# A change to a kernel

A Trainium2 kernel in Tile for eight cores. Each change is traced through the code before it is run; then its result is given, and at the end why.

## The inputs

From the reference program:

~~~python
kernel_name = 'mk_seq_postln_d1_jaxref_r8_e239b9'
~~~

The reference program's inputs, by name, type and shape, before any split over the cores:

~~~text
L0_attn_x: bfloat16 [4, 1024, 128]
L0_attn_W_attn: bfloat16 [384, 128]
L0_attn_b_attn: bfloat16 [384]
L0_attn_W_proj: bfloat16 [128, 128]
L0_attn_b_proj: bfloat16 [128]
L0_ffn_Wr: bfloat16 [128, 8]
L0_ffn_br: bfloat16 [8]
L0_ffn_W1: bfloat16 [8, 128, 512]
L0_ffn_b1: bfloat16 [8, 512]
L0_ffn_W2: bfloat16 [8, 512, 128]
L0_ffn_b2: bfloat16 [8, 128]
~~~

## The kernel

This version passes the check below.

~~~python
import math
from contextlib import ExitStack
import ml_dtypes
import numpy as np
import concourse.bass as bass
import concourse.tile as tile
from concourse import mybir
from concourse.kernels.custom_comms.operand import get_peer_info
from concourse.libnrt import ArmIdentity
F32 = mybir.dt.float32
BF16 = mybir.dt.bfloat16
ALU = mybir.AluOpType
ACTF = mybir.ActivationFunctionType
ENG = mybir.EngineType
PSUM = bass.MemoryType.PSUM
T, C, NH, HD, E, H = 1024, 128, 16, 8, 8, 512
NM = 4
NKB = 8
def input_shard_spec():
    return {"L0_attn_x": (("core_a", "core_b"), None, None)}
def _tables():
    theta = 1.0 / 10000.0 ** (2.0 * np.arange(HD // 2, dtype=np.float32) / HD)
    seq = np.arange(1, T + 1, dtype=np.float32)
    ang = np.einsum("n,d->nd", seq, theta).astype(np.float32)
    ang = np.concatenate([ang, ang], axis=-1)
    f = (np.cos(ang) + np.sin(ang)).astype(np.float32)
    fk = np.tile(f.T, (NH, 1))
    fq = np.stack([fk[:, j::2] for j in range(2)])
    k = np.arange(128)[:, None]
    i = np.arange(64)[None, :]
    tri = np.stack([(2 * i + j >= k) for j in range(2)]).astype(np.float32)
    rmask = np.zeros((128, 4), np.float32)
    for p in range(128):
        rmask[p, (p // HD) % 4] = 1.0
    return (np.ascontiguousarray(fk), np.ascontiguousarray(fq), tri, rmask,
            np.eye(128, dtype=np.float32))
def phys_of_rank(arm, r):
    base = arm.logical - arm.logical % 8
    for k in range(128):
        a = ArmIdentity(k, n=128)
        if a.logical == base + r:
            return a.pa
    raise AssertionError
ORDER = (1, 3, 2, 0)
SENDS = ((1, 3), (2, 0))
def kernel(tc, ins, outs):
    nc = tc.nc
    x_in = ins["L0_attn_x"][0]
    out = outs[0]
    fk_np, fq_np, tri_np, rmask_np, id_np = _tables()
    fk_d = nc.inline_tensor(fk_np, name="fk_tab")
    fq_d = nc.inline_tensor(fq_np, name="fq_tab")
    tri_d = nc.inline_tensor(tri_np.astype(ml_dtypes.bfloat16), name="tri_tab")
    rmask_d = nc.inline_tensor(rmask_np, name="rmask_tab")
    id_d = nc.inline_tensor(id_np, name="id_tab")
    jv = nc.sync.snap(nc.sync.partition_id() & 1)
    with ExitStack() as ctx:
        P = lambda name, bufs=1, **kw: ctx.enter_context(tc.tile_pool(name=name, bufs=bufs, **kw))
        cst = P("cst")
        wk = P("wk", 4)
        pp = P("pp", 10)
        ps_s = P("ps_s", 2, space=PSUM)
        ps_a = P("ps_a", 1, space=PSUM)
        ps_m = P("ps_m", 1, space=PSUM)
        ps_h = P("ps_h", 2, space=PSUM)
        C1 = lambda shape, dt, name: cst.tile(shape, dt, name=name)
        xk = C1([128, NKB, C], BF16, "xk")
        wa = C1([128, 3, C], BF16, "wa")
        xq = C1([128, NM, C], BF16, "xq")
        idf = C1([128, 128], F32, "idf")
        fk = C1([128, T], F32, "fk")
        fq = C1([128, 512], F32, "fq")
        tri = C1([128, 64], BF16, "tri")
        ba = C1([128, 3], BF16, "ba")
        rmask = C1([128, 4], F32, "rmask")
        bv = C1([128, C], BF16, "bv")
        bp = C1([128, C], BF16, "bp")
        wp = C1([128, C], BF16, "wp")
        wr = C1([128, E], BF16, "wr")
        wr0 = C1([128, E], BF16, "wr0")
        w1 = C1([128, E, H], BF16, "w1")
        w1r = C1([128, E, H], BF16, "w1r")
        w2 = C1([128, E, 4, C], BF16, "w2")
        b2z = C1([128, E, C], BF16, "b2z")
        xv = x_in.rearrange("(m p two) c -> two p m c", two=2, p=128)
        nc.sync.dma_start(out=xk[:, 0:4, :], in_=x_in[0:512, :].rearrange("(k p) c -> p k c", p=128))
        nc.scalar.dma_start(out=wa[:], in_=ins["L0_attn_W_attn"].rearrange("(s o) c -> o s c", s=3))
        nc.sync.dma_start(out=xq[:], in_=xv[bass.ds(jv, 1)].squeeze(0))
        nc.scalar.dma_start(out=fk[:, 0:512], in_=fk_d[:, 0:512])
        nc.sync.dma_start(out=fq[:], in_=fq_d[bass.ds(jv, 1)].squeeze(0))
        nc.sync.dma_start(out=tri[:], in_=tri_d[bass.ds(jv, 1)].squeeze(0))
        nc.sync.dma_start(out=xk[:, 4:8, :], in_=x_in[512:1024, :].rearrange("(k p) c -> p k c", p=128))
        nc.sync.dma_start(out=fk[:, 512:1024], in_=fk_d[:, 512:1024])
        nc.sync.dma_start(out=wp[:], in_=ins["L0_attn_W_proj"][:, :])
        nc.sync.dma_start(out=idf[:], in_=id_d[:, :])
        nc.sync.dma_start(out=w1[0:127], in_=ins["L0_ffn_W1"][:, 0:127, :].rearrange("e d h -> d e h"))
        nc.sync.dma_start(out=w1r[:], in_=ins["L0_ffn_W1"][:, 127, :].partition_broadcast(128))
        nc.sync.dma_start(out=w1[127:128, :, :], in_=ins["L0_ffn_b1"].rearrange("e (o h) -> o e h", o=1))
        nc.sync.dma_start(out=w2[:], in_=ins["L0_ffn_W2"].rearrange("e (p c) d -> p e c d", c=4))
        idb = C1([128, 128], BF16, "idb")
        nc.gpsimd.memset(idb[:], 1.0)
        nc.gpsimd.affine_select(idb[:], idb[:], [[-1, 128]], ALU.is_equal, 0.0, base=0, channel_multiplier=1)
        with nc.allow_non_contiguous_dma("small bias columns"):
            nc.gpsimd.dma_start(out=ba[:], in_=ins["L0_attn_b_attn"].rearrange("(s o) -> o s", s=3))
        nc.gpsimd.dma_start(out=rmask[:], in_=rmask_d[:, :])
        nc.gpsimd.dma_start(out=bv[:], in_=ins["L0_attn_b_attn"][256:384].partition_broadcast(128))
        nc.gpsimd.dma_start(out=bp[:], in_=ins["L0_attn_b_proj"][:].partition_broadcast(128))
        nc.gpsimd.dma_start(out=wr[0:127], in_=ins["L0_ffn_Wr"][0:127, :])
        nc.gpsimd.dma_start(out=wr0[:], in_=ins["L0_ffn_Wr"][127, :].partition_broadcast(128))
        nc.gpsimd.dma_start(out=wr[127:128], in_=ins["L0_ffn_br"][:].rearrange("(o e) -> o e", o=1))
        vx = C1([128, NKB, NH, HD + 1], BF16, "vx")
        nc.vector.memset(vx[:], 1.0)
        pd = [[C1([128, 8, 128], BF16, f"pd{i}{g}") for g in range(2)] for i in range(2)]
        for t in pd[0] + pd[1]:
            nc.vector.memset(t[:], 0.0)
        x1b = [C1([128, C], BF16, f"x1b{m}") for m in range(NM)]
        x1T = [C1([128, C], F32, f"x1T{m}") for m in range(NM)]
        for t in x1b + x1T:
            nc.gpsimd.memset(t[:], 1.0)
        mhalf = C1([128, 1], F32, "mhalf")
        nc.gpsimd.memset(mhalf[:], -0.5)
        nc.gpsimd.memset(b2z[:], 0.0)
        nc.gpsimd.dma_start(out=b2z[127:128, :, :], in_=ins["L0_ffn_b2"].rearrange("e (o d) -> o e d", o=1))
        land = C1([128, 7, NM, C], BF16, "land")
        ob = C1([128, NM, C], BF16, "ob")
        baf = C1([128, 3], F32, "baf")
        wrf = C1([128, E], F32, "wrf")
        wT = C1([128, 3, C], BF16, "wT")
        wpT = C1([128, C], BF16, "wpT")
        xkT = C1([128, T], BF16, "xkT")
        xqT = C1([128, 512], BF16, "xqT")
        kT = C1([128, T], BF16, "kT")
        qT = C1([128, 512], BF16, "qT")
        qm = C1([128, NM, 4, 128], BF16, "qm")
        xr = C1([128, NM, C], F32, "xr")
        scale = 1.0 / math.sqrt(HD)
        def keys_T(a, eng):
            px = ps_h.tile([128, 512], BF16, name="px", tag="h")
            for q in range(4):
                nc.tensor.transpose(px[:, q * 128:(q + 1) * 128], xk[:, a * 4 + q, :], idb[:])
            eng(xkT[:, a * 512:(a + 1) * 512], px[:])
        def keys_K(a):
            pk = ps_h.tile([128, 512], F32, name="pk", tag="h")
            sl = slice(a * 512, (a + 1) * 512)
            nc.tensor.matmul(pk[:], wT[:, 1, :], xkT[:, sl], start=True, stop=True)
            nc.vector.scalar_tensor_tensor(kT[:, sl], pk[:], baf[:, 1:2], fk[:, sl], op0=ALU.add, op1=ALU.mult)
        def keys_V(a):
            pv = ps_h.tile([128, 4, C], F32, name="pv", tag="h")
            for q in range(4):
                nc.tensor.matmul(pv[:, q, :], xkT[:, (a * 4 + q) * 128:(a * 4 + q + 1) * 128], wT[:, 2, :], start=True, stop=True)
            nc.vector.tensor_tensor(
                vx[:, a * 4:(a + 1) * 4, :, 0:HD],
                pv[:].rearrange("p k (h d) -> p k h d", h=NH),
                bv[:].rearrange("p (h d) -> p h d", h=NH).unsqueeze(1).to_broadcast([128, 4, NH, HD]),
                op=ALU.add)
        def rest():
            keys_V(0)
            yield
            keys_T(1, nc.vector.tensor_copy)
            yield
            keys_K(1)
            yield
            keys_V(1)
            yield
            nc.gpsimd.tensor_tensor(xr[:], xq[:], bp[:].unsqueeze(1).to_broadcast([128, NM, C]), op=ALU.add)
            nc.gpsimd.tensor_tensor(wrf[0:127], wr[0:127], wr0[0:127], op=ALU.subtract)
            pt = ps_h.tile([128, C], BF16, name="ptp", tag="h")
            nc.tensor.transpose(pt[:], wp[:], idb[:])
            nc.vector.tensor_copy(wpT[:], pt[:])
            yield
            for e in range(E):
                nc.gpsimd.tensor_tensor(w1[0:127, e, :], w1[0:127, e, :], w1r[0:127, e, :], op=ALU.subtract)
                yield
        def rstd(mv):
            ve = wk.tile([128, 1], F32, name="ve")
            nc.gpsimd.tensor_scalar(ve[:], mv[:, 1:2], 1e-5, None, op0=ALU.add)
            rs = wk.tile([128, 1], F32, name="rs")
            nc.gpsimd.tensor_tensor(rs[:], ve[:], mhalf[:], op=ALU.pow)
            return rs
        def stats(z):
            st = wk.tile([128, 6], F32, name="st")
            nc.vector.bn_stats(st[:], z[:])
            mv = wk.tile([128, 2], F32, name="mv")
            nc.vector.bn_aggr(mv[:], st[:])
            return mv
        tail = [False]
        busy_mo = [None]
        def post(m, acc):
            rec = wk.tile([128, NH, 1], F32, name="rec")
            nc.vector.reciprocal(rec[:], acc[:, :, HD:HD + 1])
            y = wk.tile([128, NH, HD], BF16, name="y")
            nc.vector.tensor_tensor(y[:], acc[:, :, 0:HD], rec[:].to_broadcast([128, NH, HD]), op=ALU.mult)
            yield
            yp = ps_h.tile([128, 128], BF16, name="yp", tag="h")
            nc.tensor.transpose(yp[:], y[:].rearrange("p h d -> p (h d)"), idb[:])
            yT = wk.tile([128, 128], BF16, name="yT")
            nc.vector.tensor_copy(yT[:], yp[:])
            yield
            zp = ps_h.tile([128, C], F32, name="zp", tag="h")
            nc.tensor.matmul(zp[:], yT[:], wpT[:], start=True, stop=True)
            z = wk.tile([128, C], F32, name="z")
            nc.vector.tensor_tensor(z[:], zp[:], xr[:, m, :], op=ALU.add)
            mv = stats(z)
            rs = rstd(mv)
            yield
            yield
            x1 = wk.tile([128, C], F32, name="x1")
            nc.vector.tensor_scalar(x1[:], z[:], mv[:, 0:1], rs[:], op0=ALU.subtract, op1=ALU.mult)
            nc.gpsimd.tensor_copy(x1b[m][:, 0:127], x1[:, 0:127])
            yield
            xp = ps_h.tile([128, C], F32, name="xp", tag="h")
            nc.tensor.transpose(xp[:], x1[:], idf[:])
            nc.vector.tensor_copy(x1T[m][0:127], xp[0:127])
            yield
            lp = ps_h.tile([128, E], F32, name="lp", tag="h")
            nc.tensor.matmul(lp[:], x1T[m][:], wrf[:], start=True, stop=True)
            lg = wk.tile([128, E], F32, name="lg")
            nc.vector.tensor_copy(lg[:], lp[:])
            top = wk.tile([128, 8], F32, name="top")
            nc.vector.max(top[:], lg[:])
            nm = wk.tile([128, 1], F32, name="nm")
            nc.vector.tensor_scalar(nm[:], top[:, 0:1], -1.0, None, op0=ALU.mult)
            yield
            ex = wk.tile([128, E], F32, name="ex")
            nc.scalar.activation(ex[:], lg[:], ACTF.Exp, bias=nm[:])
            yield
            em = wk.tile([128, E, 1], F32, name="em")
            sm = wk.tile([128, 1], F32, name="sm")
            nc.vector.scalar_tensor_tensor(em[:, :, 0], lg[:], top[:, 1:2], ex[:], op0=ALU.is_ge, op1=ALU.mult, accum_out=sm[:])
            D = wk.tile([128, E, 128], BF16, name="D")
            nc.gpsimd.affine_select(D[:], em[:].to_broadcast([128, E, 128]), [[0, E], [-1, 128]],
                                    ALU.is_equal, 0.0, base=0, channel_multiplier=1)
            rsm = wk.tile([128, 1], F32, name="rsm")
            nc.vector.reciprocal(rsm[:], sm[:])
            yield
            yield
            xg = wk.tile([128, E, 128], BF16, name="xg")
            for a in range(2):
                gp_ = ps_h.tile([128, 4, 128], F32, name="gp_", tag="h")
                nc.tensor.matmul(gp_[:], x1b[m][:], D[:, a * 4:(a + 1) * 4, :], start=True, stop=True)
                (nc.scalar.copy if tail[0] and a else nc.vector.tensor_copy)(xg[:, a * 4:(a + 1) * 4, :], gp_[:])
                yield
            while busy_mo[0] is not None:
                yield
            busy_mo[0] = m
            mo = ps_m.tile([128, C], F32, name="mo")
            prev = None
            def out_mm(e, hb):
                for c in range(4):
                    nc.tensor.matmul(mo[:], hb[:, c, :], w2[:, e, c, :], start=(e == 0 and c == 0), stop=False)
                nc.tensor.matmul(mo[:], xg[:, e, :], b2z[:, e, :], start=False, stop=(e == E - 1))
            for e in range(E):
                hp = (ps_s if tail[0] else ps_h).tile([128, 4, 128], F32, name="hp", tag="s" if tail[0] else "h")
                for c in range(4):
                    nc.tensor.matmul(hp[:, c, :], w1[:, e, :].rearrange("p (q c) -> p c q", c=4)[:, c, :], xg[:, e, :], start=True, stop=True)
                hb = wk.tile([128, 4, 128], BF16, name="hb")
                if tail[0] and e % 2:
                    nc.scalar.activation(hb[:], hp[:], ACTF.Relu)
                else:
                    nc.vector.tensor_scalar(hb[:], hp[:], 0.0, None, op0=ALU.max)
                if prev is not None:
                    out_mm(*prev)
                prev = (e, hb)
                yield
            out_mm(*prev)
            z2 = wk.tile([128, C], F32, name="z2")
            nc.vector.scalar_tensor_tensor(z2[:], mo[:], rsm[:], x1[:], op0=ALU.mult, op1=ALU.add)
            busy_mo[0] = None
            mv2 = stats(z2)
            rs2 = rstd(mv2)
            yield
            yield
            nc.vector.tensor_scalar(ob[:, m, :], z2[:], mv2[:, 0:1], rs2[:], op0=ALU.subtract, op1=ALU.mult)
        with tc.manual_schedule(engines={ENG.PE, ENG.Activation, ENG.DVE, ENG.Pool}):
            nc.vector.tensor_copy(baf[:], ba[:])
            pt = ps_h.tile([128, 3, C], BF16, name="pt", tag="h")
            for s in range(3):
                nc.tensor.transpose(pt[:, s, :], wa[:, s, :], idb[:])
            nc.scalar.copy(wT[:], pt[:])
            keys_T(0, nc.vector.tensor_copy)
            px = ps_s.tile([128, 512], BF16, name="pxq", tag="s")
            for q in range(4):
                nc.tensor.transpose(px[:, q * 128:(q + 1) * 128], xq[:, q, :], idb[:])
            nc.scalar.copy(xqT[:], px[:])
            pq = ps_s.tile([128, 512], F32, name="pq", tag="s")
            nc.tensor.matmul(pq[:], wT[:, 0, :], xqT[:], start=True, stop=True)
            keys_K(0)
            nc.vector.scalar_tensor_tensor(qT[:], pq[:], baf[:, 0:1], fq[:], op0=ALU.add, op1=ALU.mult)
            for r in range(4):
                o, i = qm[:, :, r, :], qT[:].rearrange("p (m q) -> p m q", m=NM)
                if r % 2 == 0:
                    nc.vector.tensor_scalar(o, i, rmask[:, r:r + 1], None, op0=ALU.mult)
                else:
                    nc.scalar.activation(o, i, ACTF.Copy, scale=rmask[:, r:r + 1])
            nc.gpsimd.memset(land[:], 0.0)
            nc.gpsimd.tensor_copy(wrf[:], wr[:])
            halves = []
            for n, m in enumerate(ORDER):
                kbs = [2 * m, 2 * m + 1] + list(range(2 * m))
                for i, kb in enumerate(kbs):
                    for gp in range(2):
                        halves.append((n, m, kb, gp, i == 0 and gp == 0, i == len(kbs) - 1 and gp == 1))
            accs = {}
            gens = [rest()]
            avq = []
            def av(item):
                (n, m, kb, gp, first, last), p = item
                if first:
                    accs[m] = ps_a.tile([128, NH, HD + 1], F32, name="acc", tag="acc")
                acc = accs[m]
                for hh in range(8):
                    h = gp * 8 + hh
                    nc.tensor.matmul(acc[:, h, :], p[:, hh, :], vx[:, kb, h, :],
                                     start=(first and hh == 0), stop=last, skip_group_check=True)
                if last:
                    gens.append(post(m, acc))
            def step():
                for g in list(gens):
                    try:
                        next(g)
                    except StopIteration:
                        gens.remove(g)
            for i, hs in enumerate(halves):
                n, m, kb, gp, first, last = hs
                half = kb == 2 * m + 1
                nq = 64 if half else 128
                q0 = 128 - nq
                s = ps_s.tile([128, 2, 512], F32, name="s", tag="s")
                for gi in range(2):
                    g = gp * 2 + gi
                    rows = slice(32 * g, 32 * g + 32)
                    nc.tensor.matmul(
                        s[:, gi, 0:4 * nq].rearrange("p (r q) -> p r q", r=4),
                        kT[rows, kb * 128:(kb + 1) * 128], qm[rows, m, :, q0:128],
                        start=True, stop=True, tile_position=(32 * g, 0))
                p = pd[n % 2][gp] if half else pp.tile([128, 8, 128], BF16, name="p")
                nc.scalar.activation(
                    p[:, :, q0:128].rearrange("p (g r) q -> p g r q", g=2),
                    s[:, :, 0:4 * nq].rearrange("p g (r q) -> p g r q", r=4), ACTF.Exp, scale=scale)
                lag = 2
                if kb >= 2 * m:
                    eng = nc.vector if half or n == NM - 1 else nc.gpsimd
                    sl = p[:, :, q0:q0 + 64]
                    eng.tensor_tensor(sl, sl, tri[:].unsqueeze(1).to_broadcast([128, 8, 64]), op=ALU.mult)
                    lag = 2 if n == NM - 1 else 4
                avq.append((i + lag, (hs, p)))
                while avq and avq[0][0] <= i:
                    av(avq.pop(0)[1])
                step()
            while avq:
                av(avq.pop(0)[1])
            tail[0] = True
            while gens:
                step()
        with tc.collective(replica_groups=[list(range(8))], shared_outs=[land[:]], sems=len(SENDS)) as cc:
            for arm in tc.SwitchCoreId([ENG.Pool], n=128):
                r = arm.logical % 8
                tgt = phys_of_rank(arm, 0)
                if not r:
                    cc.wait_entry_barrier(synchronizes=[land[:]])
                    tot = sum(bin(get_peer_info(phys_of_rank(arm, s), arm.pa).peer_dma_mask).count("1") for s in range(1, 8))
                for recv, ms in zip(cc.sems, SENDS):
                    if r:
                        info = get_peer_info(arm.pa, tgt)
                        for m in ms:
                            cc.remote_dma(land[:, r - 1, m, :], ob[:, m, :], remote_sem=recv,
                                          pid=info.peer_pid, routing_id=info.peer_routing_id,
                                          dma_engine_mask=info.peer_dma_mask)
                    else:
                        cc.wait_inc(recv, tot * len(ms), acquire=[land[:, :, m, :] for m in ms])
        ov = out.rearrange("b (m p j) c -> b j m p c", m=NM, j=2)
        engs = [nc.sync, nc.scalar]
        k = 0
        for ms in SENDS:
            for m in ms:
                for r in range(8):
                    src = ob[:, m, :] if r == 0 else land[:, r - 1, m, :]
                    engs[k % 2].dma_start(out=ov[r // 2, r % 2, m], in_=src)
                    k += 1
~~~

## The check

Each version is built for the chip and then run in the instruction-level simulator with its race detector on. The run must end, and the outputs must be finite and agree with the reference within bounds. A version can fail by a data race, a semaphore race, a deadlock, NaN or inf, wrong values, a read of memory that it has not written, or a refusal by the build. The simulator fills memory that was never written with NaN and refuses most reads of bytes that still belong to an earlier tile. Tile gives a tile its slot at its first write; tiles of one tag take their slots in the order in which the code first writes them, while other ready work may be reordered; a deadlock over slots is found when the kernel is built.

## Change 1, to the kernel above

~~~diff
--- before.py
+++ after.py
@@ -49,11 +49,12 @@
     out = outs[0]
     fk_np, fq_np, tri_np, rmask_np, id_np = _tables()
     fk_d = nc.inline_tensor(fk_np, name="fk_tab")
-    fq_d = nc.inline_tensor(fq_np, name="fq_tab")
     tri_d = nc.inline_tensor(tri_np.astype(ml_dtypes.bfloat16), name="tri_tab")
     rmask_d = nc.inline_tensor(rmask_np, name="rmask_tab")
     id_d = nc.inline_tensor(id_np, name="id_tab")
     jv = nc.sync.snap(nc.sync.partition_id() & 1)
+    jpe = nc.tensor.snap(nc.tensor.partition_id() & 1)
+    jdv = nc.vector.snap(nc.vector.partition_id() & 1)
     with ExitStack() as ctx:
         P = lambda name, bufs=1, **kw: ctx.enter_context(tc.tile_pool(name=name, bufs=bufs, **kw))
         cst = P("cst")
@@ -69,7 +70,6 @@
         xq = C1([128, NM, C], BF16, "xq")
         idf = C1([128, 128], F32, "idf")
         fk = C1([128, T], F32, "fk")
-        fq = C1([128, 512], F32, "fq")
         tri = C1([128, 64], BF16, "tri")
         ba = C1([128, 3], BF16, "ba")
         rmask = C1([128, 4], F32, "rmask")
@@ -81,23 +81,24 @@
         w1 = C1([128, E, H], BF16, "w1")
         w1r = C1([128, E, H], BF16, "w1r")
         w2 = C1([128, E, 4, C], BF16, "w2")
-        b2z = C1([128, E, C], BF16, "b2z")
+        b2p = C1([128, C], BF16, "b2p")
         xv = x_in.rearrange("(m p two) c -> two p m c", two=2, p=128)
         nc.sync.dma_start(out=xk[:, 0:4, :], in_=x_in[0:512, :].rearrange("(k p) c -> p k c", p=128))
         nc.scalar.dma_start(out=wa[:], in_=ins["L0_attn_W_attn"].rearrange("(s o) c -> o s c", s=3))
-        nc.sync.dma_start(out=xq[:], in_=xv[bass.ds(jv, 1)].squeeze(0))
-        nc.scalar.dma_start(out=fk[:, 0:512], in_=fk_d[:, 0:512])
-        nc.sync.dma_start(out=fq[:], in_=fq_d[bass.ds(jv, 1)].squeeze(0))
+        nc.sync.dma_start(out=fk[:, 0:512], in_=fk_d[:, 0:512])
         nc.sync.dma_start(out=tri[:], in_=tri_d[bass.ds(jv, 1)].squeeze(0))
         nc.sync.dma_start(out=xk[:, 4:8, :], in_=x_in[512:1024, :].rearrange("(k p) c -> p k c", p=128))
         nc.sync.dma_start(out=fk[:, 512:1024], in_=fk_d[:, 512:1024])
+        nc.sync.dma_start(out=xq[:], in_=xv[bass.ds(jv, 1)].squeeze(0))
         nc.sync.dma_start(out=wp[:], in_=ins["L0_attn_W_proj"][:, :])
-        nc.sync.dma_start(out=idf[:], in_=id_d[:, :])
         nc.sync.dma_start(out=w1[0:127], in_=ins["L0_ffn_W1"][:, 0:127, :].rearrange("e d h -> d e h"))
         nc.sync.dma_start(out=w1r[:], in_=ins["L0_ffn_W1"][:, 127, :].partition_broadcast(128))
         nc.sync.dma_start(out=w1[127:128, :, :], in_=ins["L0_ffn_b1"].rearrange("e (o h) -> o e h", o=1))
+        nc.sync.dma_start(out=idf[:], in_=id_d[:, :])
         nc.sync.dma_start(out=w2[:], in_=ins["L0_ffn_W2"].rearrange("e (p c) d -> p e c d", c=4))
         idb = C1([128, 128], BF16, "idb")
+        zz = C1([128, 512], BF16, "zz")
+        nc.vector.memset(zz[:], 0.0)
         nc.gpsimd.memset(idb[:], 1.0)
         nc.gpsimd.affine_select(idb[:], idb[:], [[-1, 128]], ALU.is_equal, 0.0, base=0, channel_multiplier=1)
         with nc.allow_non_contiguous_dma("small bias columns"):
@@ -109,26 +110,38 @@
         nc.gpsimd.dma_start(out=wr0[:], in_=ins["L0_ffn_Wr"][127, :].partition_broadcast(128))
         nc.gpsimd.dma_start(out=wr[127:128], in_=ins["L0_ffn_br"][:].rearrange("(o e) -> o e", o=1))
         vx = C1([128, NKB, NH, HD + 1], BF16, "vx")
-        nc.vector.memset(vx[:], 1.0)
         pd = [[C1([128, 8, 128], BF16, f"pd{i}{g}") for g in range(2)] for i in range(2)]
-        for t in pd[0] + pd[1]:
-            nc.vector.memset(t[:], 0.0)
         x1b = [C1([128, C], BF16, f"x1b{m}") for m in range(NM)]
         x1T = [C1([128, C], F32, f"x1T{m}") for m in range(NM)]
         for t in x1b + x1T:
             nc.gpsimd.memset(t[:], 1.0)
         mhalf = C1([128, 1], F32, "mhalf")
         nc.gpsimd.memset(mhalf[:], -0.5)
-        nc.gpsimd.memset(b2z[:], 0.0)
-        nc.gpsimd.dma_start(out=b2z[127:128, :, :], in_=ins["L0_ffn_b2"].rearrange("e (o d) -> o e d", o=1))
-        land = C1([128, 7, NM, C], BF16, "land")
-        ob = C1([128, NM, C], BF16, "ob")
+        nc.gpsimd.memset(b2p[:], 0.0)
+        nc.gpsimd.dma_start(out=b2p[0:8, :], in_=ins["L0_ffn_b2"][:, :])
+        gT = [C1([128, 128], BF16, f"gT{m}") for m in range(NM)]
+        for t in gT:
+            nc.gpsimd.memset(t[:], 0.0)
+        eps = C1([128, 1], F32, "eps")
+        nc.gpsimd.memset(eps[:], 1e-5)
+        land = C1([128, NM, 8, C], BF16, "land")
+        nc.gpsimd.memset(land[:], 0.0)
+        kTg = C1([128, 4, T], BF16, "kTg")
+        for g in range(4):
+            nc.vector.memset(kTg[:, g, 0:512], 0.0)
+        nc.vector.memset(vx[:, 0:4], 1.0)
+        nc.gpsimd.memset(vx[:, 4:8], 1.0)
+        for t in pd[0]:
+            nc.gpsimd.memset(t[:], 0.0)
+        for g in range(4):
+            nc.gpsimd.memset(kTg[:, g, 512:1024], 0.0)
+        for t in pd[1]:
+            nc.gpsimd.memset(t[:], 0.0)
         baf = C1([128, 3], F32, "baf")
         wrf = C1([128, E], F32, "wrf")
         wT = C1([128, 3, C], BF16, "wT")
         wpT = C1([128, C], BF16, "wpT")
         xkT = C1([128, T], BF16, "xkT")
-        xqT = C1([128, 512], BF16, "xqT")
         kT = C1([128, T], BF16, "kT")
         qT = C1([128, 512], BF16, "qT")
         qm = C1([128, NM, 4, 128], BF16, "qm")
@@ -139,11 +152,27 @@
             for q in range(4):
                 nc.tensor.transpose(px[:, q * 128:(q + 1) * 128], xk[:, a * 4 + q, :], idb[:])
             eng(xkT[:, a * 512:(a + 1) * 512], px[:])
-        def keys_K(a):
+        def keys_K(lo, n):
             pk = ps_h.tile([128, 512], F32, name="pk", tag="h")
-            sl = slice(a * 512, (a + 1) * 512)
-            nc.tensor.matmul(pk[:], wT[:, 1, :], xkT[:, sl], start=True, stop=True)
-            nc.vector.scalar_tensor_tensor(kT[:, sl], pk[:], baf[:, 1:2], fk[:, sl], op0=ALU.add, op1=ALU.mult)
+            sl = slice(lo, lo + n)
+            nc.tensor.matmul(pk[:, 0:n], wT[:, 1, :], xkT[:, sl], start=True, stop=True)
+            nc.vector.scalar_tensor_tensor(kT[:, sl], pk[:, 0:n], baf[:, 1:2], fk[:, sl], op0=ALU.add, op1=ALU.mult)
+        def keys_G(lo, n, engs):
+            for g in range(4):
+                r, sl = slice(32 * g, 32 * g + 32), slice(lo, lo + n)
+                engs[g % len(engs)](kTg[r, g, sl], kT[r, sl])
+        def queries(a):
+            pq = ps_s.tile([128, 256], F32, name="pq", tag="s")
+            nc.tensor.matmul(pq[:], wT[:, 0, :], xkT[:, bass.ds(jpe + 512 * a, 256, 2)], start=True, stop=True)
+            nc.vector.scalar_tensor_tensor(qT[:, 256 * a:256 * a + 256], pq[:], baf[:, 0:1],
+                                           fk[:, bass.ds(jdv + 512 * a, 256, 2)], op0=ALU.add, op1=ALU.mult)
+        def q_mask(a, r, eng):
+            o = qm[:, 2 * a:2 * a + 2, r, :]
+            i = qT[:, 256 * a:256 * a + 256].rearrange("p (m q) -> p m q", m=2)
+            if eng is nc.scalar:
+                nc.scalar.activation(o, i, ACTF.Copy, scale=rmask[:, r:r + 1])
+            else:
+                eng.tensor_scalar(o, i, rmask[:, r:r + 1], None, op0=ALU.mult)
         def keys_V(a):
             pv = ps_h.tile([128, 4, C], F32, name="pv", tag="h")
             for q in range(4):
@@ -158,20 +187,32 @@
             yield
             keys_T(1, nc.vector.tensor_copy)
             yield
-            keys_K(1)
+            keys_K(512, 512)
+            keys_G(512, 512, [nc.vector.tensor_copy, nc.gpsimd.tensor_copy])
             yield
             keys_V(1)
             yield
+            queries(1)
+            yield
+            for r in range(4):
+                q_mask(1, r, nc.vector)
             nc.gpsimd.tensor_tensor(xr[:], xq[:], bp[:].unsqueeze(1).to_broadcast([128, NM, C]), op=ALU.add)
             nc.gpsimd.tensor_tensor(wrf[0:127], wr[0:127], wr0[0:127], op=ALU.subtract)
+            yield
             pt = ps_h.tile([128, C], BF16, name="ptp", tag="h")
             nc.tensor.transpose(pt[:], wp[:], idb[:])
             nc.vector.tensor_copy(wpT[:], pt[:])
             yield
             for e in range(E):
-                nc.gpsimd.tensor_tensor(w1[0:127, e, :], w1[0:127, e, :], w1r[0:127, e, :], op=ALU.subtract)
+                nc.vector.tensor_tensor(w1[0:127, e, :], w1[0:127, e, :], w1r[0:127, e, :], op=ALU.subtract)
                 yield
         def rstd(mv):
+            if tail[0]:
+                lv = wk.tile([128, 1], F32, name="lv")
+                nc.scalar.activation(lv[:], mv[:, 1:2], ACTF.Ln, bias=eps[:])
+                rs = wk.tile([128, 1], F32, name="rs")
+                nc.scalar.activation(rs[:], lv[:], ACTF.Exp, scale=-0.5)
+                return rs
             ve = wk.tile([128, 1], F32, name="ve")
             nc.gpsimd.tensor_scalar(ve[:], mv[:, 1:2], 1e-5, None, op0=ALU.add)
             rs = wk.tile([128, 1], F32, name="rs")
@@ -224,7 +265,7 @@
             ex = wk.tile([128, E], F32, name="ex")
             nc.scalar.activation(ex[:], lg[:], ACTF.Exp, bias=nm[:])
             yield
-            em = wk.tile([128, E, 1], F32, name="em")
+            em = wk.tile([128, E, 1], BF16, name="em")
             sm = wk.tile([128, 1], F32, name="sm")
             nc.vector.scalar_tensor_tensor(em[:, :, 0], lg[:], top[:, 1:2], ex[:], op0=ALU.is_ge, op1=ALU.mult, accum_out=sm[:])
             D = wk.tile([128, E, 128], BF16, name="D")
@@ -240,6 +281,10 @@
                 nc.tensor.matmul(gp_[:], x1b[m][:], D[:, a * 4:(a + 1) * 4, :], start=True, stop=True)
                 (nc.scalar.copy if tail[0] and a else nc.vector.tensor_copy)(xg[:, a * 4:(a + 1) * 4, :], gp_[:])
                 yield
+            gp_ = ps_h.tile([8, 128], F32, name="gtp", tag="h")
+            nc.tensor.matmul(gp_[:], em[:, :, 0], idb[:], start=True, stop=True)
+            nc.vector.tensor_copy(gT[m][0:8, :], gp_[:])
+            yield
             while busy_mo[0] is not None:
                 yield
             busy_mo[0] = m
@@ -247,8 +292,9 @@
             prev = None
             def out_mm(e, hb):
                 for c in range(4):
-                    nc.tensor.matmul(mo[:], hb[:, c, :], w2[:, e, c, :], start=(e == 0 and c == 0), stop=False)
-                nc.tensor.matmul(mo[:], xg[:, e, :], b2z[:, e, :], start=False, stop=(e == E - 1))
+                    nc.tensor.matmul(mo[:], hb[:, c, :], w2[:, e, c, :], start=(e == 0 and c == 0), stop=(e == E - 1 and c == 3))
+                if e == 0:
+                    nc.tensor.matmul(mo[:], gT[m][:], b2p[:], start=False, stop=False)
             for e in range(E):
                 hp = (ps_s if tail[0] else ps_h).tile([128, 4, 128], F32, name="hp", tag="s" if tail[0] else "h")
                 for c in range(4):
@@ -270,30 +316,24 @@
             rs2 = rstd(mv2)
             yield
             yield
-            nc.vector.tensor_scalar(ob[:, m, :], z2[:], mv2[:, 0:1], rs2[:], op0=ALU.subtract, op1=ALU.mult)
+            nc.vector.tensor_scalar(land[:, m, 0, :], z2[:], mv2[:, 0:1], rs2[:], op0=ALU.subtract, op1=ALU.mult)
         with tc.manual_schedule(engines={ENG.PE, ENG.Activation, ENG.DVE, ENG.Pool}):
+            warm = ps_s.tile([128, 512], F32, name="warm", tag="s")
+            for _ in range(9):
+                nc.tensor.matmul(warm[:], zz[:, 0:128], zz[:], start=True, stop=True)
             nc.vector.tensor_copy(baf[:], ba[:])
             pt = ps_h.tile([128, 3, C], BF16, name="pt", tag="h")
             for s in range(3):
                 nc.tensor.transpose(pt[:, s, :], wa[:, s, :], idb[:])
             nc.scalar.copy(wT[:], pt[:])
             keys_T(0, nc.vector.tensor_copy)
-            px = ps_s.tile([128, 512], BF16, name="pxq", tag="s")
-            for q in range(4):
-                nc.tensor.transpose(px[:, q * 128:(q + 1) * 128], xq[:, q, :], idb[:])
-            nc.scalar.copy(xqT[:], px[:])
-            pq = ps_s.tile([128, 512], F32, name="pq", tag="s")
-            nc.tensor.matmul(pq[:], wT[:, 0, :], xqT[:], start=True, stop=True)
-            keys_K(0)
-            nc.vector.scalar_tensor_tensor(qT[:], pq[:], baf[:, 0:1], fq[:], op0=ALU.add, op1=ALU.mult)
+            queries(0)
+            keys_K(256, 256)
             for r in range(4):
-                o, i = qm[:, :, r, :], qT[:].rearrange("p (m q) -> p m q", m=NM)
-                if r % 2 == 0:
-                    nc.vector.tensor_scalar(o, i, rmask[:, r:r + 1], None, op0=ALU.mult)
-                else:
-                    nc.scalar.activation(o, i, ACTF.Copy, scale=rmask[:, r:r + 1])
-            nc.gpsimd.memset(land[:], 0.0)
-            nc.gpsimd.tensor_copy(wrf[:], wr[:])
+                q_mask(0, r, nc.scalar)
+            keys_G(256, 256, [nc.vector.tensor_copy])
+            keys_K(0, 256)
+            keys_G(0, 256, [nc.vector.tensor_copy])
             halves = []
             for n, m in enumerate(ORDER):
                 kbs = [2 * m, 2 * m + 1] + list(range(2 * m))
@@ -327,12 +367,10 @@
                 q0 = 128 - nq
                 s = ps_s.tile([128, 2, 512], F32, name="s", tag="s")
                 for gi in range(2):
-                    g = gp * 2 + gi
-                    rows = slice(32 * g, 32 * g + 32)
                     nc.tensor.matmul(
                         s[:, gi, 0:4 * nq].rearrange("p (r q) -> p r q", r=4),
-                        kT[rows, kb * 128:(kb + 1) * 128], qm[rows, m, :, q0:128],
-                        start=True, stop=True, tile_position=(32 * g, 0))
+                        kTg[:, gp * 2 + gi, kb * 128:(kb + 1) * 128], qm[:, m, :, q0:128],
+                        start=True, stop=True)
                 p = pd[n % 2][gp] if half else pp.tile([128, 8, 128], BF16, name="p")
                 nc.scalar.activation(
                     p[:, :, q0:128].rearrange("p (g r) q -> p g r q", g=2),
@@ -363,17 +401,13 @@
                     if r:
                         info = get_peer_info(arm.pa, tgt)
                         for m in ms:
-                            cc.remote_dma(land[:, r - 1, m, :], ob[:, m, :], remote_sem=recv,
+                            cc.remote_dma(land[:, m, r, :], land[:, m, 0, :], remote_sem=recv,
                                           pid=info.peer_pid, routing_id=info.peer_routing_id,
                                           dma_engine_mask=info.peer_dma_mask)
                     else:
-                        cc.wait_inc(recv, tot * len(ms), acquire=[land[:, :, m, :] for m in ms])
-        ov = out.rearrange("b (m p j) c -> b j m p c", m=NM, j=2)
-        engs = [nc.sync, nc.scalar]
-        k = 0
+                        cc.wait_inc(recv, tot * len(ms), acquire=[land[:, m, 1:8, :] for m in ms])
+        ov = out.rearrange("b (m p j) c -> m p b (j c)", m=NM, j=2)
         for ms in SENDS:
-            for m in ms:
-                for r in range(8):
-                    src = ob[:, m, :] if r == 0 else land[:, r - 1, m, :]
-                    engs[k % 2].dma_start(out=ov[r // 2, r % 2, m], in_=src)
-                    k += 1
+            for k, m in enumerate(ms):
+                [nc.sync, nc.scalar][k % 2].dma_start(
+                    out=ov[m], in_=land[:, m, :, :].rearrange("p (b j) c -> p b (j c)", j=2))
~~~

### Trace

1. The diff, hunk by hunk.
 - Inputs: `fq_d` goes; `jpe` and `jdv` are snapped on PE and DVE.
 - Tiles: `fq`, `b2z`, `xqT` and `ob` go; `b2p`, `zz`, `gT`, `eps` and `kTg` [128,4,1024] arrive; `land` becomes [128, NM, 8, C].
 - DMA: `xq` and `idf` load later; the `fk` first half moves to the sync queue.
 - Memsets for `vx`, `pd`, `kTg` and `land` are regrouped over DVE and Pool.
 - Helpers: `keys_K(lo, n)`, `keys_G`, `queries` and `q_mask`.
 - `rest()`: gains `queries(1)` and four `q_mask(1, ...)`; the `w1` subtract moves to DVE.
 - `rstd`: gains a Ln/Exp branch in the tail.
 - `post`: `em` becomes BF16, a `gtp` PSUM tile (tag `h`) feeds `gT[m]`, and the b2 term becomes one matmul.
 - Prologue: `warm` matmuls on tag `s`, and new query and key steps. The lines `nc.gpsimd.memset(land[:], 0.0)` and `nc.gpsimd.tensor_copy(wrf[:], wr[:])` are deleted.
 - Scores: full 128-row contraction with `kTg`, no `tile_position`.
 - Collective and output: local data sits in `land[:, m, 0]`, peers in `land[:, m, r]`; one DMA per m.

2. Queries. `xkT[:, bass.ds(jpe + 512 * a, 256, 2)]` visits, for a=1 and jpe=1, columns 513, 515, ..., 513+510=1023, which is inside 1024. Column 512a+2i+j over 256 values gives m=2a for i<128 and m=2a+1 after, the same order as `xv` with `(m p two)`. The `fk` factor uses the same columns, as `fk[:, j::2]` did. For a=0 the reads stay in columns 0..511, written by `keys_T(0)`; the `fk` bytes come from the first sync DMA. How the builder tracks a register-held start is not in the printed lines; the values themselves agree.

3. Are `qm[:, 2:4]` and the upper `kTg` columns written before use? ORDER starts with m=1, whose kbs are 2, 3, 0, 1, making eight halves i=0..7, all on keys below 512. `step()` advances `rest()`: i=0 keys_V(0), i=1 keys_T(1), i=2 keys_K/keys_G at 512, i=3 keys_V(1), i=4 queries(1), i=5 the four masks. m=3 starts at i=8 with kb=6. Its writers precede it in program order, so Tile derives the dependencies.

4. Score algebra. `kTg` is zeroed in both halves for all four g, then rows 32g..32g+31 of group g are filled. `qm[:, m, r]` is non-zero where (p//8)%4 == r. The product over 128 rows leaves head 4g+r, as before. The zeros cover every row outside the group, so no unwritten row is contracted. The copies keep input and output on the same partitions.

5. PSUM. `s` takes 4096 bytes, two banks, two buffers: 4 banks. `ps_a` takes 1, `ps_m` 1 and `ps_h` 2, making 8. `warm` (2048 B) and `pq` (1024 B) fit in slots of tag `s`; `gtp` fits tag `h`. `warm` has no reader but finishes in PE order, and later tiles in its slot are written by PE as well. The mid-loop `pq` at i=4 waits for an earlier `s`, freed by its Exp, which is earlier in program order; no cycle shows. The SBUF change is about +8 KiB for `kTg` and a few KiB for the other new tiles and the larger `land`, less the removed tiles, far from the limit.

6. The b2 term. `gtp` = em.T @ idb, an [8,128] result with bf16 operands; `gT[m]` rows 8..127 are zeroed, rows 0..7 copied. `b2p` rows 0..7 hold b2 and the rest zero. `mo` then gains the sum over e of em[p,e]*b2[e,:]. That matches the former ones row of `xg` against `b2z`, still before the `rsm` scale. The group starts at e=0, c=0 and stops at e=7, c=3. Correct.

7. Collective. Peers r=1..7 write `land[:, m, r]` on core 0, and `acquire` lists `land[:, m, 1:8, :]`. Slot 0 is written by DVE and read as the remote source and by the output DMA, both under Tile's tracking. The zero memset of `land` moved earlier rather than vanishing. The output view maps r = 2b+j on both sides.

8. The deleted `nc.gpsimd.tensor_copy(wrf[:], wr[:])`. Who now writes `wrf`? The tile is `wrf = C1([128, E], F32, "wrf")`, with no memset. The remaining writer is in `rest()`: `nc.gpsimd.tensor_tensor(wrf[0:127], wr[0:127], wr0[0:127], op=ALU.subtract)`. That covers partitions 0..126. Partition 127 should hold the router bias, which reaches `wr[127:128]` by DMA from `L0_ffn_br`; only the deleted copy moved it into `wrf`. A search of the added lines for `wrf` finds none.

9. Is partition 127 read? In `post`: `nc.tensor.matmul(lp[:], x1T[m][:], wrf[:], start=True, stop=True)`. Both operands span 128 partitions, and `x1T[m]` row 127 is 1.0 from its memset, so the contraction takes 1.0 times `wrf[127, :]`. Those 32 bytes in `cst` (bufs=1, a tile of its own) have no writer in the program. The simulator fills them with NaN, and every element of `lp` depends on them: all eight logits of all 128 tokens. This occurs on all eight cores at the first `post`, m=1, whatever the schedule.

10. Other riders. The tail `rstd` computes exp(-0.5*ln(var+1e-5)) with `eps` as a written [128,1] bias, finite. `wk` tag `rs` is shared by both branches at the same shape. Moving the `w1` subtract to DVE keeps it before the first FFN use in program order.

11. Weighing. The query slicing, masked-key layout, b2 matmul and landing layout close. The one certain fault is that `wrf[127]` is read by the router matmul without any write. It is met as a read of never-written memory; if the run only notices its effect, the same fault appears as NaN in the logits and output. The forecast is the unwritten read, with NaN as the neighbouring label.

Verdict before the run: it reads memory that it has not written, or goes out of bounds (chance of passing: 3 in 100).

### Result

The version read memory that it had not written, or went out of bounds.

~~~text
concourse.bass_interp.WorkerFailure: Worker process crashed during simulation: 1 (exit code 1), 2 (exit code 1), 3 (exit code 1), 4 (exit code 1), 5 (exit code 1), 6 (exit code 1), 7 (exit code 1), 8 (exit code 1)
Worker 1 raised RuntimeError: Attempt to read data for sbuf tensor wrf_216 (id: 47) accessed memory that's partially uninitialized
(The other workers' errors are in this exception's `raised`, and on stderr.)
~~~

## Trying a fix

Steps 8 and 9 found this fault. The message names `wrf_216`, the [128, E] tile `wrf`, as partially uninitialized: partitions 0 to 126 are written, 127 is not. Worker 1 reports it; the other workers' errors are not printed. The full copy is restored just before the subtract.

~~~diff
--- before.py
+++ after.py
@@ -198,4 +198,5 @@
                 q_mask(1, r, nc.vector)
             nc.gpsimd.tensor_tensor(xr[:], xq[:], bp[:].unsqueeze(1).to_broadcast([128, NM, C]), op=ALU.add)
+            nc.gpsimd.tensor_copy(wrf[:], wr[:])
             nc.gpsimd.tensor_tensor(wrf[0:127], wr[0:127], wr0[0:127], op=ALU.subtract)
             yield
~~~

The copy writes all 128 partitions, so row 127 holds the router bias; the subtract then replaces rows 0 to 126. Both precede the first router matmul in program order, and Tile orders the two writes. No tile or PSUM bank is added. The risk is a second fault behind the first: the new b2 matmul, the Ln branch, the sends from `land` and the merged output DMAs lie later. Their shapes and writers close on reading, so a pass is likely. Chance of passing: 87 in 100.

The patched version passed the check.

The pass confirms that the missing row was what stopped the run, and that the later code, from the FFN to the merged output DMAs, holds in the simulator; the patched version was not run on a chip. The patch cures the fault and keeps the rest of the change; it gives up only the deletion of one small Pool copy. By the code, the place in the prologue where the copy stood before would serve as well; that was not run. No hunk was tested alone.

## Why change 1 failed

The rule comes from the check: a matmul like the router's may not read SBUF bytes that were never written. Before the change, `nc.gpsimd.tensor_copy(wrf[:], wr[:])` filled all 128 partitions ahead of the subtract, and so carried the router bias from `wr[127:128]` into the row that the subtract leaves alone.

By the code a chip would be harmed too: row 127 of `x1T` is 1.0, so leftover SBUF bytes would be added to the logits in place of `br`. Not run.

The trace in hindsight. The cause was found. Steps 8 and 9 decided it, and both hold.

Step 6 is wrong where it speaks of "the former ones row of `xg`". The ones are column 127 of `x1b[m]`; after the matmul with `D`, row 127 of `xg` held the gate values em[p,e]. The conclusion of that step stands, because the old product with `b2z` was that same sum. Step 2's "first sync DMA" is loose: the load of `fk[:, 0:512]` is the second DMA on the sync queue, after that of `xk[:, 0:4, :]`, and nothing in the step depends on it.

Step 11 left open whether the run would name the read or its NaN; the message names the read. Step 2's doubt about register-held starts, which rested on unprinted builder lines, and step 5's slot order are settled for the check only: the patched version keeps both.

To carry over. When a change deletes a write to a tile, list which bytes of the tile, partitions and columns, the remaining writers cover before each reader, and compare them with the range that the reader takes.
